# A change to a kernel

A Trainium2 kernel in raw Bass. Each change is traced through the code before it is run; then its result is given, and at the end why.

## The inputs

The reference program's inputs, by name, type and shape:

~~~text
x: float32 [6250, 64]
src: int32 [200000]
dst: int32 [200000]
edge_attr_32: float32 [200000, 32]
L0_gnn_W_int: float32 [160, 64]
L0_gnn_b_int: float32 [64]
L0_gnn_g_int: float32 [64]
L0_gnn_be_int: float32 [64]
L0_gnn_W_upd: float32 [160, 64]
L0_gnn_b_upd: float32 [64]
L0_gnn_g_upd: float32 [64]
L0_gnn_be_upd: float32 [64]
L0_gnn_g_bn: float32 [64]
L0_gnn_be_bn: float32 [64]
L1_gnn_w_l: float32 [64, 64]
L1_gnn_w_r: float32 [64, 64]
L1_gnn_b: float32 [64]
L2_gnn_nb_W: float32 [3, 64, 64]
L2_gnn_nb_b: float32 [3, 64]
L2_gnn_self_W: float32 [3, 64, 64]
L2_gnn_self_b: float32 [3, 64]
L2_gnn_att1_W: float32 [3, 128, 64]
L2_gnn_att1_b: float32 [3, 64]
L2_gnn_att2_W: float32 [3, 64, 1]
L2_gnn_att2_b: float32 [3, 1]
L3_gnn_W1: float32 [96, 64]
L3_gnn_b1: float32 [64]
L3_gnn_W2: float32 [64, 64]
L3_gnn_b2: float32 [64]
L3_gnn_gamma: float32 [64]
L3_gnn_beta: float32 [64]
~~~

## The kernel

This version passes the check below. Parts that the changes do not touch are left out, as marked.

~~~python
import concourse.bass as bass
from concourse import mybir
from contextlib import ExitStack
import numpy as np
fp32 = mybir.dt.float32
i32 = mybir.dt.int32
bf16 = mybir.dt.bfloat16
fp8 = mybir.dt.float8e4
u32 = mybir.dt.uint32
ALU = mybir.AluOpType
ACT = mybir.ActivationFunctionType
AX = mybir.AxisListType
P = 128
N = 6250
F = 64
# ... lines 16 to 28 left out
NBT = 288
CHUNKS_MAX = (E + (C - 1) * NB * NB) // C
assert (CHUNKS_MAX + (P - 1) * NB) // P + -(-(P * EC - E) // (C * P)) <= NBT
IT = NBT
BATCH = C
# ... lines 34 to 49 left out
    def __init__(self, eng, sem, per_step=0, k=None, before=0):
        self.eng, self.sem, self.n = eng, sem, before
        self.base = 0 if k is None else k * per_step
        self.last = before + per_step
# ... lines 54 to 72 left out
    def sem(self, name):
        self.sems.append(self.nc.alloc_semaphore(name=name))
        return self.sems[-1]
# ... lines 76 to 80 left out
    ctx = Stage(nc)
    return ctx, [ctx.sem(n) for n in names]
# ... lines 83 to 94 left out
        last = nc.tensor.matmul(flat[:, c:min(c + 512, flat.shape[1])], m.zeros_b[:, 0:P], m.zeros_b[:, 0:min(512, flat.shape[1] - c)],
                                start=first, stop=not first)
# ... lines 97 to 114 left out
    for it in range(first):
# ... lines 116 to 125 left out
    for it in range(first + rounds * 4, IT):
        step(it, it % 4, it // 4, it + 1 < IT, o)
def each8(eng, step, first=0):
    for it in range(first):
# ... lines 130 to 134 left out
    for it in range(first + rounds * 8, IT):
        step(it, it % 4, it // 4, it % 8, it // 8, it + 1 < IT)
def each12(eng, step, first=0, o=None, per=0):
    for it in range(first):
# ... lines 139 to 148 left out
    for it in range(first + rounds * 12, IT):
# ... lines 150 to 153 left out
    for it in range(first):
# ... lines 155 to 164 left out
    for it in range(first + rounds * 16, IT):
# ... lines 166 to 168 left out
def stage_constants(nc, m, a):
    ctx, (made, loaded, ordered) = stage(nc, ["const_made", "x_loaded", "const_order"])
    with ctx, nc.Block() as block:
        @block.sync
        def _(sp):
            sp.wait_ge(ordered, 1)
            full = NB - 1
            sp.dma_start(m.X[:, 0:full, :], a["x"][0:full * P, :].rearrange("(b p) f -> p b f", p=P)).then_inc(loaded, 16)
            sp.dma_start(m.X[0:N - full * P, full, :], a["x"][full * P:N, :]).then_inc(loaded, 16)
# ... lines 178 to 181 left out
        def _(pool):
# ... lines 183 to 190 left out
            nc.gpsimd.memset(m.valid[:], 1.0).then_inc(made, 1)
# ... lines 192 to 209 left out
        def _(dve):
            nc.vector.memset(m.X[:], 0.0).then_inc(ordered, 1)
# ... lines 212 to 237 left out
def stage_count(nc, m, a):
    ROWS = 20
    STEPS = EC // HT
    with Stage(nc) as ctx:
        def sem(n):
            return ctx.sem(f"count_{n}")
        def sb(n, s, d=fp32):
            return ctx.enter_context(nc.sbuf_tensor(f"count_{n}", s, d))
        def ps(n):
            return ctx.enter_context(nc.psum_tensor(f"count_{n}", [P, 512], fp32))
        made, loaded, cleared, flat, zeroed = (sem(n) for n in ("made", "loaded", "cleared", "flat", "zeroed"))
        order, hot, counted, chunked, before_done, turned, turned_s, total, batched, tabled, gate = (sem(n) for n in (
            "order", "hot", "counted", "chunked", "before_done", "turned", "turned_s", "total", "batched", "tabled", "gate"))
# ... lines 251 to 265 left out
        with nc.Block() as block:
# ... lines 267 to 295 left out
            def _(pe):
                def add_up(b, j, first, last):
                    pe.wait_ge(hot, b + 1)
                    pe.sem_inc(gate, 1)
                    for t in range(HT):
                        ins = nc.tensor.matmul(count_ps[0:NBK, 0:NBK], oh[:, j, :, t, 0], oh[:, j, :, t, 1],
                                               start=first and t == 0, stop=last and t == HT - 1)
                    ins.then_inc(counted, 1)
# ... lines 304 to 374 left out
def stage_place(nc, m, a):
    G = 8
# ... lines 377 to 381 left out
    ctx = Stage(nc)
    with ctx:
        def sem(n):
            return ctx.sem(f"place_{n}")
        def sb(n, s, d=fp32):
            return ctx.enter_context(nc.sbuf_tensor(f"place_{n}", s, d))
        def ps(n, s, d=fp32):
            return ctx.enter_context(nc.psum_tensor(f"place_{n}", s, d))
# ... lines 390 to 411 left out
        after = row_ps[:, 8:10, :].rearrange("p a n -> p (a n)").bitcast(fp32)
        slot = row_ps[:, 10, 0:64].bitcast(fp32).rearrange("p (t i) -> p t i", i=2)
        seventh = row_ps[:, 10, 64:96].bitcast(fp32)
        at, batch, part, there, t_batch = (row_ps[:, 11, i * 32:i * 32 + 32].bitcast(i32) if i < 4 else
                                           row_ps[:, 10, 96:128].bitcast(i32) for i in range(5))
        nothing = row_ps[:, 12, 0:32].bitcast(fp32)
# ... lines 418 to 422 left out
        blanked, hot, counted, turned, ran, ranked, found, picked, placed, order, gate = (sem(n) for n in (
            "blanked", "hot", "counted", "turned", "ran", "ranked", "found", "picked", "placed", "order", "gate"))
# ... lines 425 to 427 left out
        with nc.Block() as block:
# ... lines 429 to 547 left out
            def _(dve):
# ... lines 549 to 566 left out
                def step(g, i, s, times):
# ... lines 568 to 577 left out
                    for t in range(G):
                        last = nc.vector.scalar_tensor_tensor(out=same[:, t, :], in0=pair_row[:, i, t * P:(t + 1) * P],
                                                              scalar=pair_now[:, half, t:t + 1], in1=after,
                                                              op0=ALU.is_equal, op1=ALU.mult,
                                                              accum_out=rank[:, half * G + t:half * G + t + 1])
# ... lines 583 to 654 left out
    ctx, (order, var_sem, std_sem) = stage(nc, [f"{name}_{s}" for s in ("order", "var", "std")])
# ... lines 656 to 669 left out
    ctx, (done, taken) = stage(nc, [f"{name}_{s}" for s in ("done", "taken")])
# ... lines 671 to 694 left out
    ctx, (done, taken) = stage(nc, [f"{name}_{s}" for s in ("done", "taken")])
# ... lines 696 to 724 left out
    ctx, (order,) = stage(nc, [f"{name}_order"])
# ... lines 726 to 729 left out
def stage_parts(nc, name, x, parts, made=None):
    ctx, (order, ready, whole, rest, mid, low) = stage(nc, [f"{name}_{n}" for n in ("order", "ready", "whole", "rest", "mid", "low")])
    with ctx:
        left = ctx.enter_context(nc.sbuf_tensor(f"{name}_left", [P, 2, STEP, x.shape[2]], fp32))
        with nc.Block() as block:
            @block.vector
            def _(dve):
# ... lines 737 to 739 left out
                def last(k):
                    at = slice(k * STEP, (k + 1) * STEP)
                    dve.wait_ge(mid, k + 1)
                    nc.vector.tensor_tensor(parts[:, at, 2, :], left[:, k % 2, :, :], parts[:, at, 1, :], ALU.subtract).then_inc(low, 1)
                for k in range(NB // STEP):
# ... lines 745 to 748 left out
                    nc.vector.tensor_tensor(left[:, k % 2, :, :], x[:, at, :], parts[:, at, 0, :], ALU.subtract).then_inc(rest, 1)
# ... lines 750 to 753 left out
            def _(act):
                def middle(k):
                    act.wait_ge(rest, k + 1)
# ... lines 757 to 764 left out
def stage_product_parts(nc, m, name, turned, w, width, parts):
    ctx, (done, whole, rest, mid, low) = stage(nc, [f"{name}_{n}" for n in ("done", "whole", "rest", "mid", "low")])
    with ctx:
        ps = [ctx.enter_context(nc.psum_tensor(f"{name}_ps{j}", [P, 8, P], fp32)) for j in range(2)]
        left = ctx.enter_context(nc.sbuf_tensor(f"{name}_left", [P, 2, STEP, width], fp32))
        with nc.Block() as block:
            @block.tensor
            def _(pe):
                for k in range(NB // STEP):
                    if k >= 2:
                        pe.wait_ge(rest, k - 1)
# ... lines 776 to 780 left out
            def _(dve):
                def last(k):
                    dve.wait_ge(mid, k + 1)
                    nc.vector.tensor_tensor(parts[:, k * STEP:(k + 1) * STEP, 2, :], left[:, k % 2, :, :],
                                            parts[:, k * STEP:(k + 1) * STEP, 1, :], ALU.subtract).then_inc(low, 1)
                for k in range(NB // STEP):
# ... lines 787 to 789 left out
                    nc.vector.tensor_tensor(left[:, k % 2, :, :], ps[k % 2][:, 0:STEP, 0:width],
                                            parts[:, k * STEP:(k + 1) * STEP, 0, :], ALU.subtract).then_inc(rest, 1)
# ... lines 792 to 795 left out
            def _(act):
                def middle(k):
                    act.wait_ge(rest, k + 1)
# ... lines 799 to 813 left out
def stage_attention(nc, m, l, turned, row_part3, col_part3):
    ctx, (inner, relued, outer, biased, whole, rest, mid, low) = stage(nc, [f"att{l}_{s}" for s in (
        "inner", "relued", "outer", "biased", "whole", "rest", "mid", "low")])
    HALF = STEP * P // 2
    ROUNDS = NB // STEP
    with ctx:
        hidden_ps = [ctx.enter_context(nc.psum_tensor(f"att{l}_hid{j}", [P, 2, 512], fp32)) for j in range(2)]
        out_ps = [ctx.enter_context(nc.psum_tensor(f"att{l}_out{j}", [P, 8, 2 * F], fp32)) for j in range(2)]
        hidden = ctx.enter_context(nc.sbuf_tensor(f"att{l}_hidden", [P, 2, STEP * P], fp32))
        row_part = ctx.enter_context(nc.sbuf_tensor(f"att{l}_row", [P, 2, STEP, F], fp32))
        col_part = ctx.enter_context(nc.sbuf_tensor(f"att{l}_col", [P, 2, STEP, F], fp32))
        with nc.Block() as block:
            @block.tensor
            def _(pe):
# ... lines 828 to 835 left out
                for k in range(ROUNDS):
# ... lines 837 to 839 left out
                    if k >= 2:
                        pe.wait_ge(rest, 2 * k - 2)
# ... lines 842 to 846 left out
            def _(dve):
                def last(k):
# ... lines 849 to 851 left out
                    nc.vector.tensor_tensor(row_part3[:, at, 2, :], row_part[:, k % 2, :, :], row_part3[:, at, 1, :],
                                            ALU.subtract).then_inc(low, 1)
                for k in range(ROUNDS):
# ... lines 855 to 863 left out
                    nc.vector.tensor_tensor(col_part[:, k % 2, :, :], out_ps[k % 2][:, 0:STEP, F:2 * F], col_part3[:, at, 0, :],
                                            ALU.subtract).then_inc(rest, 1)
                    dve.wait_ge(whole, 2 * k + 2)
                    nc.vector.tensor_tensor(row_part[:, k % 2, :, :], row_part[:, k % 2, :, :], row_part3[:, at, 0, :],
                                            ALU.subtract).then_inc(rest, 1)
                last(ROUNDS - 1)
            @block.scalar
            def _(act):
# ... lines 872 to 877 left out
                def middle(k):
                    at = slice(k * STEP, (k + 1) * STEP)
                    act.wait_ge(rest, 2 * k + 1)
                    nc.scalar.copy(col_part3[:, at, 1, :], col_part[:, k % 2, :, :]).then_inc(mid, 1)
                    act.wait_ge(rest, 2 * k + 2)
# ... lines 883 to 895 left out
    ctx, (order, summed, var_sem, std_sem) = stage(nc, ["gn_order", "gn_summed", "gn_var", "gn_std"])
# ... lines 897 to 927 left out
    ctx, (order, d_sem, mean_sem, var_sem, std_sem, neg_sem, log_sem, a_order) = stage(nc, ["co_" + s for s in (
        "order", "diff", "mean", "var", "std", "neg", "log", "act_order")])
# ... lines 930 to 978 left out
def stage_conv_spread(nc, m, src3):
    W = 2 * F
    ctx = Stage(nc)
    with ctx:
        def sem(n):
            return ctx.sem(f"cs_{n}")
        def sem4(n):
            return [sem(f"{n}{i}") for i in range(4)]
        def sb(n, s, d=fp32):
            return ctx.enter_context(nc.sbuf_tensor(f"cs_{n}", s, d))
# ... lines 989 to 1000 left out
        twice = sb("twice", [P, P], bf16)
# ... lines 1002 to 1005 left out
        hot, parted, copied, turn, turned_s, spread, taken_a, taken_v, order, gate = (sem(n) for n in (
            "hot", "parted", "copied", "turn", "turned_s", "spread", "taken_a", "taken_v", "order", "gate"))
# ... lines 1008 to 1010 left out
        with nc.Block() as block:
            @block.sync
            def _(sp):
# ... lines 1014 to 1033 left out
                sp.wait_ge(bits_stored, 16 * (IT // 8))
            @block.gpsimd
            def _(pool):
                nc.gpsimd.memset(past[:], float(P * NBT)).then_inc(limits, 1)
                pool.wait_ge(limits, 1)
                def tail(it, i, k):
# ... lines 1040 to 1044 left out
                    nc.gpsimd.tensor_tensor(u[:, i, C * W + C:UW], m.spare[:, bass.ds(it, 1)], past[:], ALU.subtract).then_inc(tailed, 1)
# ... lines 1046 to 1059 left out
            def _(dve):
                dve.sem_inc(taken_v, 2)
                nc.vector.tensor_scalar(twice[:], m.ident_b[:], 2.0, None, ALU.mult).then_inc(doubled, 1)
                for i in range(4):
                    dve.sem_inc(hot_stored[i], 16)
                def prepare(it, i, k):
# ... lines 1066 to 1072 left out
                    rest, last = e4[:, i % 2, :, 1, :], e4[:, i % 2, :, 2, :]
                    nc.vector.tensor_tensor(rest, e, upper(e), ALU.subtract).then_inc(order, 1)
                    dve.wait_ge(order, it + 1)
                    dve.sem_inc(gate, 1)
                    nc.vector.tensor_tensor(last, rest, upper(rest), ALU.subtract).then_inc(parted, 1)
# ... lines 1078 to 1105 left out
                dve.wait_ge(taken_v, IT + 2)
                own_rows(nc, dve, place[:], beyond[:], m.map[:], mapped)
            @block.scalar
            def _(act):
# ... lines 1110 to 1126 left out
                def step(it, i, k, b, g, more):
# ... lines 1128 to 1135 left out
                    nc.scalar.activation(u[:, i, SPLIT * W:C * W].rearrange("p (t f) -> p t f", f=W), u_ps[i % 2][:, SPLIT:C, :],
                                         ACT.Copy, scale=0.5).then_inc(taken_a, 1)
# ... lines 1138 to 1178 left out
def stage_conv_stats(nc, m, dst3, sum_acc, square_acc):
    W = 2 * F
    ctx = Stage(nc)
    with ctx:
        def sem(n):
            return ctx.sem(f"ct_{n}")
        def sem4(n):
            return [sem(f"{n}{i}") for i in range(4)]
        def sb(n, s, d=fp32):
            return ctx.enter_context(nc.sbuf_tensor(f"ct_{n}", s, d))
# ... lines 1189 to 1199 left out
        hot, turn, turned_s, spread, valued, squared, added, totaled, gate = (sem(n) for n in (
            "hot", "turn", "turned_s", "spread", "valued", "squared", "added", "totaled", "gate"))
# ... lines 1202 to 1204 left out
        with nc.Block() as block:
# ... lines 1206 to 1224 left out
            def _(dve):
# ... lines 1226 to 1258 left out
                dve.wait_ge(totaled, IT + 3)
                nc.vector.tensor_copy(sum_acc[:], total_ps)
                nc.vector.tensor_tensor(place[:], place[:], m.spare[:], ALU.min).then_inc(limited, 1)
# ... lines 1262 to 1289 left out
            def _(pe):
# ... lines 1291 to 1312 left out
                def add_up(it, j):
                    pe.wait_ge(valued, it + 3)
                    pe.sem_inc(gate, 1)
                    nc.tensor.matmul(total_ps.rearrange("p c w -> p (c w)"), m.ident[:], v[:, j, 0:4, :].rearrange("p c w -> p (c w)"),
                                     start=False, stop=False)
                    nc.tensor.matmul(total_ps[:, 0:BATCH - 4, :].rearrange("p c w -> p (c w)"), m.ident[:],
                                     v[:, j, 4:BATCH, :].rearrange("p c w -> p (c w)"), start=False, stop=False).then_inc(totaled, 1)
# ... lines 1320 to 1324 left out
def stage_conv_messages(nc, m, dst3, scale, acc):
    W = 2 * F
    ctx = Stage(nc)
    with ctx:
        def sem(n):
            return ctx.sem(f"cm_{n}")
        def sb(n, s, d=fp32):
            return ctx.enter_context(nc.sbuf_tensor(f"cm_{n}", s, d))
# ... lines 1333 to 1343 left out
        scaled, spread, valued, gated, near, damped, softened, opened, weighed, summed, added, order, gate = (sem(n) for n in (
            "scaled", "spread", "valued", "gated", "near", "damped", "softened", "opened", "weighed", "summed", "added", "order", "gate"))
        hot_d = m.hot_d.bitcast(bf16)
        with nc.Block() as block:
            @block.sync
            def _(sp):
# ... lines 1350 to 1355 left out
                def step(it, s, i, k, more, _):
# ... lines 1357 to 1359 left out
                    if look_ahead(it, 12):
                        sp.wait_ge(weighed, it + 3)
# ... lines 1362 to 1384 left out
            def _(pe):
                def spread_in(it, i, group):
                    pe.wait_ge(staged, it + 1)
                    pe.wait_ge(turned_came[i], group * 16 + 16)
# ... lines 1389 to 1395 left out
                def step(it, s, i, k, more, _):
# ... lines 1397 to 1399 left out
                    pe.wait_ge(weighed, it + 3)
# ... lines 1401 to 1410 left out
            def _(act):
# ... lines 1412 to 1421 left out
                def damp(group, s):
                    act.wait_ge(near, group + 1)
                    act.sem_inc(gate, 1)
                    nc.scalar.activation(log[:, s, :, :, :], log[:, s, :, :, :], ACT.Exp, scale=-1.0).then_inc(damped, 1)
                def soften(group, s):
                    act.wait_ge(damped, group + 1)
# ... lines 1428 to 1433 left out
                def step(it, s, i, k, more, _):
                    group = k * 3 + s + 1
# ... lines 1436 to 1458 left out
            def _(dve):
# ... lines 1460 to 1462 left out
                dve.sem_inc(weighed, 2)
# ... lines 1464 to 1475 left out
                def open_up(it, s, i, k):
                    dve.wait_ge(softened, k * 3 + s + 1)
                    dve.sem_inc(gate, 1)
                    n = s * 4 + i
                    nc.vector.scalar_tensor_tensor(out=v[:, n, :, F:W], in0=v[:, n, :, F:W], scalar=0.0,
                                                   in1=log[:, s, i, :, :], op0=ALU.max, op1=ALU.add).then_inc(opened, 1)
                def weigh(it, s, i, k):
# ... lines 1483 to 1487 left out
                    nc.vector.tensor_tensor(message[:, i % 2, :, :], v[:, n, :, 0:F], v[:, n, :, F:W], ALU.mult).then_inc(weighed, 1)
# ... lines 1489 to 1515 left out
def stage_pack_spread(nc, m, name, turned_dram, table, parts, out, bits_dram):
    ctx = Stage(nc)
    with ctx:
        def sem(n):
            return ctx.sem(f"{name}_{n}")
        def sb(n, s, d=fp32):
            return ctx.enter_context(nc.sbuf_tensor(f"{name}_{n}", s, d))
# ... lines 1523 to 1531 left out
        spread, taken, chosen, packed, gate = (sem(n) for n in ("spread", "taken", "chosen", "packed", "gate"))
        words = turned[:].rearrange("p s i t n -> p (s i) (t n)").bitcast(u32)
        with nc.Block() as block:
            @block.sync
            def _(sp):
# ... lines 1537 to 1554 left out
                for h in range(2):
                    sp.wait_ge(bits_stored[h], 16 * (IT // 16))
# ... lines 1557 to 1606 left out
def stage_spread(nc, m, name, bits_dram, table, parts, out):
    ctx = Stage(nc)
    with ctx:
        def sem(n):
            return ctx.sem(f"{name}_{n}")
        def sb(n, s, d=fp32):
            return ctx.enter_context(nc.sbuf_tensor(f"{name}_{n}", s, d))
# ... lines 1614 to 1619 left out
        unpacked, staged, spread, taken, gate = (sem(n) for n in ("unpacked", "staged", "spread", "taken", "gate"))
        words = turned[:].rearrange("p i t n -> p i (t n)").bitcast(u32)
        with nc.Block() as block:
            @block.sync
            def _(sp):
                def load(group, h):
                    sp.dma_start(bits[:, h:h + 1, :], bits_dram[:, bass.ds(group, 1), :]).then_inc(bits_came[h], 16)
# ... lines 1627 to 1667 left out
            def _(act):
                act.sem_inc(taken, 4)
                def step(it, s, i, h, b, k, more):
# ... lines 1671 to 1674 left out
                    nc.scalar.activation(rows[:, s, i, :, :], rows_ps[i][:], ACT.Copy, scale=0.5).then_inc(taken, 1)
                each16(act, step, first=16)
def stage_mlp_spread(nc, m, parts):
    ctx = Stage(nc)
    with ctx:
        def sem(n):
            return ctx.sem(f"ms_{n}")
        def sb(n, s, d=fp32):
            return ctx.enter_context(nc.sbuf_tensor(f"ms_{n}", s, d))
# ... lines 1684 to 1688 left out
        rows_ps = [ctx.enter_context(nc.psum_tensor(f"ms_rows_ps{i}", [P, 8, F], fp32))[:, 0:BATCH, :] for i in range(4)]
        bits_came = [sem(f"bits_came{h}") for h in range(2)]
        e_came, written = [sem(f"e_came{s}") for s in range(4)], [sem(f"written{s}") for s in range(4)]
        unpacked, staged, spread, taken, gate = (sem(n) for n in ("unpacked", "staged", "spread", "taken", "gate"))
        words = turned[:].rearrange("p i t n -> p i (t n)").bitcast(u32)
        with nc.Block() as block:
            @block.sync
            def _(sp):
                def load_bits(group, h):
                    sp.dma_start(bits[:, h:h + 1, :], m.bits_s[:, bass.ds(group, 1), :]).then_inc(bits_came[h], 16)
# ... lines 1699 to 1751 left out
            def _(act):
                act.sem_inc(taken, 4)
                def step(it, s, i, h, b, k, more):
                    act.wait_ge(spread, it + 5)
                    if i == 0 and (not isinstance(it, int) or it > 15):
# ... lines 1757 to 1764 left out
def stage_sum(nc, m, name, acc, degree):
    ctx = Stage(nc)
    with ctx:
        def sem(n):
            return ctx.sem(f"{name}_{n}")
        def sb(n, s, d=fp32):
            return ctx.enter_context(nc.sbuf_tensor(f"{name}_{n}", s, d))
# ... lines 1772 to 1778 left out
        place, bank = sb("place", [1, P * QR], i32), sb("bank", [1, P * QR])
        sums = ctx.enter_context(nc.psum_tensor(f"{name}_sums_ps", [P, 7, 512], fp32))
        warm = ctx.enter_context(nc.psum_tensor(f"{name}_warm_ps", [P, 512], fp32))
        flat = sums[:].rearrange("p b f -> p (b f)")
        came, rows_came = [sem(f"came{n}") for n in range(12)], [sem(f"rows_came{n}") for n in range(12)]
        indexed, halved, parted, summed, order, tabled, gate = (sem(n) for n in ("indexed", "halved", "parted", "summed", "order", "tabled", "gate"))
        table_rows = m.cols_all.rearrange("p n w -> (p n) w")
        with nc.Block() as block:
# ... lines 1787 to 1798 left out
            def _(act):
                def next_indices(it, s):
                    nc.scalar.copy(index[:, s * 4:(s + 1) * 4], m.map_d[:, bass.ds(it, 4)]).then_inc(indexed, 1)
                def step(it, s, i, k, more, _):
                    if i == 0 and look_ahead(it, 8):
                        if s > 0:
                            act.wait_ge(rows_came[s * 4 - 1], k * 16 + 16)
                        elif not isinstance(it, int) or it > 0:
# ... lines 1807 to 1813 left out
            def _(pool):
                def step(it, s, i, k, more, _):
                    if i == 0:
                        pool.wait_ge(indexed, k * 3 + s + 1)
                    if not isinstance(it, int) or it > 11:
# ... lines 1819 to 1824 left out
            def _(dve):
                o = Order(dve, order)
                def first_low(it, n, k):
# ... lines 1828 to 1830 left out
                    nc.vector.tensor_tensor(low[:, n % 4, :], rows[:, n, :], upper(rows[:, n, :]), ALU.subtract).then_inc(halved, 1)
                def step(it, s, i, k, more, order):
# ... lines 1833 to 1837 left out
                    nc.vector.tensor_tensor(lowest[:, i, :, 0:F], low[:, i, :].rearrange("p (t f) -> p t f", f=F),
                                            upper(low[:, i, :].rearrange("p (t f) -> p t f", f=F)), ALU.subtract).then_inc(parted, 1)
# ... lines 1840 to 1842 left out
                o.then(nc.vector.tensor_scalar(bank[:], bank[:], WHOLE, WHOLE, ALU.add, ALU.subtract))
# ... lines 1844 to 1849 left out
                dve.wait_ge(summed, IT + 5)
# ... lines 1851 to 1876 left out
def stage_masks(nc, m, l, row_part3, mask, rowsum):
    name = f"mask{l}"
    OCT = 8 * BATCH
    OCTS = IT // 8
    ctx = Stage(nc)
    with ctx:
        def sem(n):
            return ctx.sem(f"{name}_{n}")
        def sb(n, s, d=fp32):
            return ctx.enter_context(nc.sbuf_tensor(f"{name}_{n}", s, d))
        bits = sb("bits", [P, 2, WORDS], u32)
        turned = sb("turned", [P, 16, BATCH, P], fp8)
        words = turned[:].rearrange("p i t n -> p i (t n)").bitcast(u32)
# ... lines 1890 to 1907 stand in the diff
        unpacked, doubled = sem("unpacked"), sem("doubled")
        indexed, own, both, laid, hid, logits, opened, masked, summed, order, gate = (sem(n) for n in (
            "indexed", "own", "both", "laid", "hid", "logits", "opened", "masked", "summed", "order", "gate"))
        widened, weighed = sem("widened"), sem("weighed")
        table = m.cols_all.rearrange("p n w -> (p n) w")
        with nc.Block() as block:
            @block.sync
            def _(sp):
                def load(group, h):
                    sp.dma_start(bits[:, h:h + 1, :], m.bits_s[:, bass.ds(group, 1), :]).then_inc(bits_came[h], 16)
                def load_hot(group, h):
                    sp.dma_start(onehot[:, h, :, :, :].rearrange("p i t n -> p (i t n)").bitcast(fp32).rearrange("p (b w) -> p b w", b=8),
                                 m.hot_s[:, bass.ds(group * 8, 8), :]).then_inc(hot_came[h], 16)
                def step(it, s, i, h, b, k, more):
# ... lines 1922 to 1924 left out
                    if b == 2 and (not isinstance(it, int) or it > 31):
# ... lines 1926 to 1932 left out
                for group in range(OCTS - 2, OCTS):
                    sp.wait_ge(summed, group - 1)
                    load_hot(group, group % 2)
# ... lines 1936 to 1946 left out
                                                     compute_op=ALU.add).then_inc(arrived[n], 16)
                    else:
                        nc.gpsimd.indirect_dma_start(cols[:, n, :], None, table,
                                                     bass.IndirectOffsetOnAxis(index[:, n:n + 1], 0)).then_inc(arrived[n], 16)
                each16(pool, step)
            @block.scalar
            def _(act):
                blocks = Blocks(nc, act, m.table_s)
                def stage_own(it, n):
                    block = blocks.of(it, n % 4)
                    nc.scalar.copy(now[:, n, :, :], row_part3[:, bass.ds(block[0], 1), :, :]
# ... lines 1958 to 1971 stand in the diff
                        nc.scalar.copy(index[:, n:n + 4], m.map[:, bass.ds(it, 4)]).then_inc(indexed, 1)
                    if b == 5 and (not isinstance(it, int) or it > 15):
                        open_up(k * 2 + h - 2, h)
                    if n % 2:
                        act.wait_ge(own, k * 8 + n // 2 + 1)
                        act.sem_inc(gate, 1)
                        nc.scalar.activation(cols[:, n, :], own_ps[n // 2 % 2].rearrange("p c f -> p (c f)"),
                                             ACT.Copy, scale=0.5).then_inc(laid, 1)
                act.sem_inc(laid, 2)
                nc.scalar.activation(first[:], m.att2_b[:, l:l + 1], ACT.Sigmoid)
# ... lines 1982 to 1989 stand in the diff
                add_zeros(nc, m, sums, True)
                pe.wait_ge(doubled, 1)
                def collect(group, h, k):
                    pe.wait_ge(hot_came[h], k * 16 + 16)
                    pe.wait_ge(masked, group + 1)
                    pe.sem_inc(gate, 1)
                    for q in range(8):
                        blocks = quads.of(group * 8 + q, q % 4)
                        for t in range(BATCH):
                            last = nc.tensor.matmul(block_of(sums, blocks[0]), onehot[:, h, q, t, :], mask3[:, h, q * BATCH + t, :],
                                                    start=False, stop=False)
# ... lines 2001 to 2011 left out
                def both_parts(it, n, k):
# ... lines 2013 to 2015 left out
                    pe.wait_ge(hid, it + 9)
                    pe.wait_ge(arrived[n], k * 16 + 16)
                    pe.sem_inc(gate, 1)
                    nc.tensor.matmul(to.rearrange("p c f -> p (c f)"), twice[:], cols[:, n, :], start=True, stop=False)
# ... lines 2020 to 2024 left out
                def step(it, s, i, h, b, k, more):
# ... lines 2026 to 2030 left out
                    if b == 4 and (not isinstance(it, int) or it > 23):
# ... lines 2032 to 2035 left out
                for group in range(OCTS - 3, OCTS):
                    collect(group, group % 2, group // 2)
                add_zeros(nc, m, sums, False).then_inc(summed, 1)
            @block.vector
            def _(dve):
                o = Order(dve, order)
                nc.vector.tensor_scalar(twice[:], m.ident[:], 2.0, None, ALU.mult).then_inc(doubled, 1)
                o.then(nc.vector.tensor_scalar(half_att2[:], m.att2[:, l, :], 0.5, None, ALU.mult))
                o.then(nc.vector.tensor_copy(att2, m.att2[:, l, :]))
                o.then(nc.vector.memset(gamma[:], GAMMA))
                dve.sem_inc(hid, 16)
                dve.sem_inc(logits, 1)
# ... lines 2048 to 2053 left out
                def weigh(group, h, part):
                    here, q = mask[:, bass.ds(group * OCT, OCT)], mask3[:, h, :, :]
                    if part == 0:
                        dve.wait_ge(widened, group + 1)
                        dve.sem_inc(gate, 1)
                        nc.vector.tensor_scalar(here, logit[:, h, :], 1.0, None, ALU.min).then_inc(weighed, 1)
                        return
                    dve.wait_ge(weighed, group * 4 + part)
                    if part == 1 and (not isinstance(group, int) or group > 1):
                        dve.wait_ge(summed, group - 1)
                    dve.sem_inc(gate, 1)
# ... lines 2065 to 2083 stand in the diff
                                                   op0=ALU.max, op1=ALU.mult).then_inc(hid, 1)
                    if look_ahead(it, 12):
                        unpack(it + 12, (n + 12) % 16, (h + 1) % 2 if b < 4 else h, (b + 4) % 8, k + h if b < 4 else k + 1)
                    if b < 4 and (not isinstance(it, int) or it > 15):
                        weigh(k * 2 + h - 2, h, b + 1)
                    if b == 7 and (not isinstance(it, int) or it > 7):
                        weigh(k * 2 + h - 1, (h + 1) % 2, 0)
# ... lines 2091 to 2097 stand in the diff
                for part in range(1, 5):
                    weigh(OCTS - 2, 0, part)
                for part in range(5):
                    weigh(OCTS - 1, 1, part)
                dve.wait_ge(summed, OCTS + 1)
                nc.vector.tensor_copy(rowsum, sums)
def stage_hop(nc, m, name, mask, acc):
    ctx = Stage(nc)
    with ctx:
        def sem(n):
            return ctx.sem(f"{name}_{n}")
        def sb(n, s, d=fp32):
            return ctx.enter_context(nc.sbuf_tensor(f"{name}_{n}", s, d))
# ... lines 2111 to 2114 left out
        sums = ctx.enter_context(nc.psum_tensor(f"{name}_sums_ps", [P, 56, F], fp32))
        warm = ctx.enter_context(nc.psum_tensor(f"{name}_warm_ps", [P, 512], fp32))
        came, arrived = [sem(f"came{n}") for n in range(12)], [sem(f"arrived{n}") for n in range(12)]
        indexed, weighted, seventh, halved, parted, summed, gate = (sem(n) for n in (
            "indexed", "weighted", "seventh", "halved", "parted", "summed", "gate"))
        table = m.cols_all.rearrange("p n w -> (p n) w")
        with nc.Block() as block:
# ... lines 2122 to 2133 left out
            def _(pool):
                def step(it, s, i, k, more, _):
# ... lines 2136 to 2138 left out
                    if not isinstance(it, int) or it > 11:
# ... lines 2140 to 2145 left out
            def _(act):
                def next_indices(it, s):
                    nc.scalar.copy(index[:, s * 4:(s + 1) * 4], m.map[:, bass.ds(it, 4)]).then_inc(indexed, 1)
                def step(it, s, i, k, more, _):
# ... lines 2150 to 2154 left out
                    for t in range(BATCH - 1):
                        last = nc.scalar.activation(parts[:, i, 0, t * F:(t + 1) * F], x[:, s * 4 + i, t, :], ACT.Copy,
# ... lines 2157 to 2163 left out
            def _(dve):
# ... lines 2165 to 2171 left out
                def step(it, s, i, k, more, _):
                    whole, rest, last = (parts[:, i, q, :] for q in range(3))
# ... lines 2174 to 2176 left out
                    nc.vector.tensor_tensor(rest, whole, upper(whole), ALU.subtract).then_inc(halved, 1)
# ... lines 2178 to 2182 left out
                    nc.vector.tensor_tensor(last, rest, upper(rest), ALU.subtract).then_inc(parted, 1)
                scale_seventh(0, 0, 0)
                each12(dve, step)
                dve.wait_ge(summed, IT + 5)
# ... lines 2187 to 2204 left out
def build(nc, a, out):
    m = Net()
    top = ExitStack()
    with top:
        def sb(n, s, d=fp32, ctx=top):
            return ctx.enter_context(nc.sbuf_tensor(n, s, d))
        def dram(n, s, d=fp32):
            return nc.dram_tensor(n, s, d).ap()
        m.X, m.H = sb("X", [P, NB, F]), sb("H", [P, NB, F])
# ... lines 2214 to 2216 left out
        m.valid, m.zeros_b = sb("valid", [P, P]), sb("zeros_b", [P, 512], bf16)
# ... lines 2218 to 2222 left out
        m.att2, m.att2_b = sb("att2", [P, LAYERS, F]), sb("att2_b", [P, LAYERS])
# ... lines 2224 to 2226 left out
        m.spare = sb("spare", [P, NBT])
# ... lines 2228 to 2233 left out
        m.bits_s, m.bits_d = (dram(n, [P, IT // 8, WORDS], u32) for n in ("bits_s", "bits_d"))
        m.e_turned = dram("e_turned", [P, NBT, C * P // 2])
        with ExitStack() as sort:
            m.before, m.after = sb("before", [P, P], ctx=sort), sb("after", [P, P], ctx=sort)
# ... lines 2238 to 2248 left out
        with ExitStack() as conv:
            scale, shift = sb("bn_scale", [P, 2 * F], ctx=conv), sb("bn_shift", [P, 2 * F], ctx=conv)
            node3 = sb("node3", [P, NB, 3, 2 * F], bf16, conv)
            with ExitStack() as kept:
                part_dst = sb("part_dst", [P, NB, 2 * F], ctx=kept)
                stage_norm(nc, m, "n0", m.X[:], m.H[:])
# ... lines 2255 to 2273 left out
        stage_norm(nc, m, "n1", m.X[:], m.H[:])
# ... lines 2275 to 2284 left out
        with ExitStack() as sage:
# ... lines 2286 to 2288 left out
            stage_product(nc, m, "p2", [(turned_m, m.w_l[:]), (turned_h, m.w_r[:])], m.X[:], F, plus=m.X[:])
        stage_norm(nc, m, "n2", m.X[:], m.H[:])
# ... lines 2291 to 2331 left out
def stage_degree(nc, m, l, rowsum, inv_root, x, scaled3):
    ctx, (order, rooted, ready, made, whole, rest, mid) = stage(nc, [f"deg{l}_{s}" for s in (
        "order", "rooted", "ready", "made", "whole", "rest", "mid")])
    with ctx:
        scaled = ctx.enter_context(nc.sbuf_tensor(f"deg{l}_scaled", [P, NB, F], fp32))
        with nc.Block() as block:
            @block.vector
            def _(dve):
# ... lines 2340 to 2352 left out
                for k in range(NB // STEP):
                    at = slice(k * STEP, (k + 1) * STEP)
                    dve.wait_ge(whole, k + 1)
                    nc.vector.tensor_tensor(scaled[:, at, :], scaled[:, at, :], scaled3[:, at, 0, :], ALU.subtract).then_inc(rest, 1)
# ... lines 2357 to 2360 left out
            def _(act):
                act.wait_ge(ready, 1)
                nc.scalar.activation(inv_root[:], inv_root[:], ACT.Sqrt).then_inc(rooted, 1)
                def middle(k):
                    at = slice(k * STEP, (k + 1) * STEP)
                    act.wait_ge(rest, k + 1)
# ... lines 2367 to 2374 left out
def stage_last_norm(nc, m, inverse, out):
    ctx, (order, var_sem, std_sem, ready, stored) = stage(nc, ["ln_" + s for s in ("order", "var", "std", "ready", "stored")])
    with ctx:
        stat = ctx.enter_context(nc.sbuf_tensor("ln_stat", [P, 2, NB], fp32))
        square = ctx.enter_context(nc.sbuf_tensor("ln_sq", [P, NB, F], fp32))
        with nc.Block() as block:
            @block.vector
            def _(dve):
# ... lines 2383 to 2388 left out
                nc.vector.tensor_tensor(m.H[:], m.H[:], m.X[:], ALU.add).then_inc(ready, 1)
# ... lines 2390 to 2420 left out
~~~

## The check

Each version is built for the chip and then run in the instruction-level simulator with its race detector on. The run must end, and the outputs must be finite and agree with the reference within bounds. A version can fail by a data race, a semaphore race, a deadlock, NaN or inf, wrong values, a read of memory that it has not written, or a refusal by the build. The simulator fills memory that was never written with NaN and refuses most reads of bytes that still belong to an earlier tile. The race detector takes semaphore waits and drains, with what follows from them, as order. Queue order serves between TensorE's matmuls and transposes, except in the row-tile case below; on another engine it does not order a compute instruction's write after an earlier compute instruction's read, whatever the distance. It also counts as data races, when nothing orders them, two engines on one PSUM bank and 32-partition quadrant, reads included; two matmuls from different row tiles of one tiling mode into one bank and quadrant; and two Pool instructions in which different Q7 cores both read or both write the same 16 partitions, the cores being counted from each operand's start partition. A wait on an engine's compute instruction covers its earlier compute instructions. Most reads of SBUF or PSUM bytes last written under another tensor's name are refused, padding included.

## Change 1, to the kernel above

~~~diff
--- before.py
+++ after.py
@@ -1890,18 +1890,21 @@
         onehot = sb("onehot", [P, 2, 8, BATCH, P], bf16)
         cols = sb("cols", [P, 16, C * F])
         index = sb("index", [P, 16], i32)
-        hidden = sb("hidden", [P, 2, 2 * BATCH, F])
+        hidden = sb("hidden", [P, 4, 2 * BATCH, F])
+        BY_ACT = 3
+        ADDED = BATCH - BY_ACT
+        accumulated = sem("accumulated")
         logit = sb("logit", [P, 2, OCT])
-        rest = sb("rest", [P, OCT])
+        rest = m.spare[:, 0:OCT]
         gamma = sb("gamma", [P, 1])
         now = sb("now", [P, 16, 3, F], bf16)
         staged = sem("staged")
         mask3 = sb("mask3", [P, 2, OCT, 3], bf16)
         first = sb("first", [P, 1])
-        twice, half_att2 = sb("twice", [P, P]), sb("half_att2", [P, F])
+        twice, half_att2 = m.valid, sb("half_att2", [P, F])
         own_ps, both_ps = ([ctx.enter_context(nc.psum_tensor(f"{name}_{n}_ps{j}", [P, 8, F], fp32))[:, 0:BATCH, :] for j in range(w)]
                            for n, w in (("own", 2), ("both", 4)))
-        att2 = ctx.enter_context(nc.psum_tensor(f"{name}_att2_ps", [P, 512], fp32))[:, 0:F]
+        att2, spent = (x[:, i * F:(i + 1) * F] for x in [ctx.enter_context(nc.psum_tensor(f"{name}_att2_ps", [P, 512], fp32))] for i in range(2))
         sums = ctx.enter_context(nc.psum_tensor(f"{name}_sums_ps", [P, 512], fp32))[:, 0:3 * NB].rearrange("p (b c) -> p b c", c=3)
         bits_came, hot_came = [sem(f"bits_came{h}") for h in range(2)], [sem(f"hot_came{h}") for h in range(2)]
         arrived = [sem(f"arrived{n}") for n in range(16)]
@@ -1958,14 +1961,24 @@
                                    .rearrange("p a q f -> p (a q) f")).then_inc(staged, 1)
                 def open_up(group, h):
                     act.wait_ge(logits, group * 4 + 5)
+                    act.wait_ge(accumulated, group * 8 + 8)
                     act.sem_inc(gate, 1)
                     nc.scalar.activation(logit[:, h, :], logit[:, h, :], ACT.Sigmoid, bias=m.att2_b[:, l:l + 1]).then_inc(opened, 1)
                     act.wait_ge(opened, group + 1)
                     nc.scalar.activation(logit[:, h, :], logit[:, h, :], ACT.Relu, scale=ZETA - GAMMA, bias=gamma[:, 0:1]).then_inc(widened, 1)
+                def add_up(it, n):
+                    act.wait_ge(hid, it + 17)
+                    act.sem_inc(gate, 1)
+                    for t in range(ADDED, BATCH):
+                        last = nc.scalar.activation(spent, hidden[:, n // 2 % 4, n % 2 * BATCH + t, :], ACT.Copy,
+                                                    accum_out=logit[:, n // 8, n % 8 * BATCH + t:n % 8 * BATCH + t + 1])
+                    last.then_inc(accumulated, 1)
                 def step(it, s, i, h, b, k, more):
                     n = s * 4 + i
                     act.wait_ge(hid, it + 5)
                     act.sem_inc(gate, 1)
+                    if not isinstance(it, int) or it > 11:
+                        add_up(it - 12, (n + 4) % 16)
                     if look_ahead(it, 4):
                         stage_own(it + 4, (n + 4) % 16)
                     if i == 0:
@@ -1982,8 +1995,12 @@
                 for n in range(4):
                     stage_own(n, n)
                 each16(act, step, first=32)
-                for group in range(OCTS - 2, OCTS):
-                    open_up(group, group % 2)
+                for it in range(IT - 12, IT - 8):
+                    add_up(it, it % 16)
+                open_up(OCTS - 2, 0)
+                for it in range(IT - 8, IT):
+                    add_up(it, it % 16)
+                open_up(OCTS - 1, 1)
             @block.tensor
             def _(pe):
                 quads = Blocks(nc, pe, m.table_s)
@@ -2065,19 +2082,20 @@
                     if part == 1:
                         nc.vector.tensor_copy(q[:, :, 0], here).then_inc(weighed, 1)
                     elif part == 2:
-                        nc.vector.tensor_tensor(rest[:], here, q[:, :, 0], ALU.subtract).then_inc(weighed, 1)
+                        nc.vector.tensor_tensor(rest, here, q[:, :, 0], ALU.subtract).then_inc(weighed, 1)
                     elif part == 3:
-                        nc.vector.tensor_copy(q[:, :, 1], rest[:]).then_inc(weighed, 1)
+                        nc.vector.tensor_copy(q[:, :, 1], rest).then_inc(weighed, 1)
                     else:
-                        nc.vector.tensor_tensor(q[:, :, 2], rest[:], q[:, :, 1], ALU.subtract).then_inc(masked, 1)
+                        nc.vector.tensor_tensor(q[:, :, 2], rest, q[:, :, 1], ALU.subtract).then_inc(masked, 1)
                 def step(it, s, i, h, b, k, more):
-                    n, j, r = s * 4 + i, i % 2, i // 2
+                    n, j, r = s * 4 + i, i % 2, (s * 4 + i) // 2 % 4
                     if j:
                         dve.wait_ge(arrived[n], k * 16 + 16)
                     else:
                         dve.wait_ge(both, k * 8 + n // 2 + 1)
-                        if not isinstance(it, int) or it > 3:
-                            dve.wait_ge(logits, k * 8 + n // 2)
+                        if not isinstance(it, int) or it > 7:
+                            dve.wait_ge(logits, k * 8 + n // 2 - 2)
+                            dve.wait_ge(accumulated, it - 6)
                     dve.sem_inc(gate, 1)
                     part, att = (cols[:, n, :].rearrange("p (c f) -> p c f", f=F), att2) if j else (both_ps[n // 2 % 4], half_att2[:])
                     nc.vector.scalar_tensor_tensor(out=hidden[:, r, j * BATCH:(j + 1) * BATCH, :], in0=part, scalar=0.0, in1=b2(att, BATCH),
@@ -2091,7 +2109,9 @@
                     if j:
                         dve.wait_ge(hid, it + 17)
                         dve.sem_inc(gate, 1)
-                        nc.vector.tensor_reduce(logit[:, h, (b - 1) * BATCH:(b + 1) * BATCH], hidden[:, r, :, :], AX.X, ALU.add).then_inc(logits, 1)
+                        nc.vector.tensor_reduce(logit[:, h, (b - 1) * BATCH:(b + 1) * BATCH].rearrange("p (a c) -> p a c", c=BATCH)[:, :, 0:ADDED],
+                                                hidden[:, r, :, :].rearrange("p (a c) f -> p a c f", c=BATCH)[:, :, 0:ADDED, :],
+                                                AX.X, ALU.add).then_inc(logits, 1)
                 for x in range(12):
                     unpack(x, x, x // 8, x % 8, 0)
                 each16(dve, step, first=32)
~~~

### Trace

1. Hunks in order.
 - Buffers: `hidden` goes from 2 to 4 slots. `BY_ACT = 3`, `ADDED` and the semaphore `accumulated` are new. `rest` becomes `m.spare[:, 0:OCT]` and `twice` becomes `m.valid`. `att2` and the new `spent` are both cut from the one tensor `att2_ps`.
 - ScalarE: `open_up` gains a wait on `accumulated`. `add_up` is new and writes `spent` and `logit`. It is called in `step` for it - 12.
 - ScalarE tail: `add_up` and `open_up` are interleaved.
 - VectorE: `rest` loses its `[:]`. `r` cycles over 4, and the slot waits change.
 - VectorE: `tensor_reduce` covers only the first `ADDED` columns of each half.

2. Shapes. C is defined in left-out lines. `seventh` and the 8-wide PSUM tiles cut to `0:BATCH` suggest 7, so BATCH = 7, OCT = 56, ADDED = 4. The reduce output is `[P, 2, 4]` and its input `[P, 2, 4, 64]`, reduced over X, so shapes agree. `add_up` fills t = 4, 5, 6 at `n % 8 * BATCH + t`. For n = 9 that is columns 11 to 13 of half 1, while the reduce at b = 1 writes 0..3 and 7..10. The columns are disjoint and together complete.

3. Does the hidden slot get reused too early? Pair p uses slot p % 4. At it = 8 (p = 4, slot 0) the waits are `logits` >= 4 - 2 + ... = 0*8 + 8//2 + 0 - 2 = 2 and `accumulated` >= 2. `logits` starts at 1, so 2 means pair 0 is reduced; `accumulated` 2 means steps 0 and 1 are summed. At it = 286 (k = 17, n = 14) it waits for 141, meaning pairs 0..139, and `accumulated` >= 280, steps 0..279. Pair 143 needs pair 139, steps 278 and 279. The slot is protected by both waits.

4. Does `add_up` read finished data? `hid` starts at 16 with `dve.sem_inc(hid, 16)` and rises once a step, so `act.wait_ge(hid, it + 17)` means VectorE step `it` is done. At ScalarE step 12, `add_up(0, 4)` would be wrong if n were 0; here n = 12, and `(12 + 4) % 16` = 0, which is right. Its slot is 0 // 2 % 4 = 0. At it = 13 the call is `add_up(1, 1)`, slot 0, second half. In the tail, `add_up(276, 4)` to `add_up(279, 7)`, then `add_up(280, 8)` to `add_up(287, 15)`. The count reaches 288, and `open_up(35, 1)` needs 35*8 + 8 = 288. Met.

5. Can `open_up` stall on its new wait? At it = 8g + 5 it opens group g - 2 and needs `accumulated` >= 8g - 8, that is steps up to 8g - 9. ScalarE has by then issued `add_up` up to 8g - 7, in front of it on its own queue. Only the VectorE progress already demanded is needed. No cycle here.

6. Can VectorE and ScalarE wait on each other? VectorE at even step d needs `add_up(d - 7)`, issued in ScalarE step d + 5, whose own wait is `hid` >= d + 10, step d - 7 done. That pair is consistent. ScalarE steps up to d + 4 also need `own` from TensorE, whose step body is partly left out (2020 to 2035); nothing printed closes a cycle.

7. Who touches the bank of `att2_ps`? The tensor is `[P, 512]` fp32, 2 KiB per partition, one whole bank. `att2` is columns 0..63 and `spent` columns 64..127 of that same bank, on all 128 partitions. The total is 2 + 4 + 1 + 1 = 8 banks, so it is a bank of its own but shared by these two slices. The generator yields two access patterns, legal as operands; ScalarE may write fp32 to PSUM.
 VectorE reads it at every odd step: `att = ... att2 if j`, passed as `in1=b2(att, BATCH)`. ScalarE writes it three times per `add_up`: `nc.scalar.activation(spent, hidden[...], ACT.Copy, accum_out=...)`. The Trainium skill's PSUM page says two engines on one bank and 32-partition quadrant collide even at disjoint columns, so disjoint slices do not help. What matters is whether a wait separates them.

8. Take `add_up(0)` in ScalarE step 12. Its waits are `hid` >= 17 in both the step head and `add_up`; those order it after VectorE step 0 only. VectorE steps 1, 3 and 5 read `att2`. Is any of them before it? That would need `hid` >= 18 or more, or a `logits`, `own` or `arrived` value carrying it. Earlier ScalarE steps wait on `own` for step 11, which needs `staged` and earlier `laid` work, none of it printed as depending on step 5 of VectorE. Is any of them after it? Step 5 waits `arrived[5]`, produced after ScalarE's `laid` of step 5, long before ScalarE step 12. The even steps 2, 4 and 6 carry no `accumulated` wait, since `it > 7` is false; step 8 waits `accumulated` >= 2 and is the first one held.

9. A middle trip: m = 100, ScalarE step 112 waits `hid` >= 117, VectorE step 100. VectorE step 101 is odd and reads `att2`; it waits only for `arrived[5]`, and its predecessor step 100 waited `accumulated` >= 94, `add_up(93)`. Step 102 waits for 96, `add_up(95)`. The first step that must follow `add_up(100)` is 108. Steps 101, 103, 105 are unordered against the writes of `spent`. The suspicion stands: the added waits protect `hidden` and `logit`, not this bank. The reads and writes recur on nearly every trip.

10. Remaining places. Three Copies in one `add_up` write the same `spent` bytes with no wait between them. VectorE's `tensor_copy(att2, ...)` is before any `hid` increment, so it precedes ScalarE's writes.

11. `logit` reuse: group g + 2 columns are written by ScalarE only after VectorE's matching step, which follows the `weigh` of group g. Closed by `act.wait_ge(hid, it + 17)`.

12. `rest` on `m.spare`: part 2 writes it before part 3 reads, with `weighed` waits between. Whether a later stage still needs `m.spare` or the ones of `m.valid` (`memset(m.valid[:], 1.0)`, now overwritten by twice the identity) lies in left-out lines; a later reader would give wrong values. SBUF growth: `hidden` adds 2*14*64*4 = 7168 bytes, offset partly by `rest` and `twice`; the total cannot be formed.

13. Weighing. The bank shared by `att2` reads on VectorE and `spent` writes on ScalarE has no ordering wait from the first `add_up` on, and the check counts that as a data race. The lost `m.valid` content is only possible and would show later. The forecast is a data race as a PSUM bank conflict inside the masks stage.

Verdict before the run: it fails with a data race (chance of passing: 6 in 100).

### Result

The version failed with a data race.

~~~text
PsumBankConflict: PSUM bank conflict (core 0): Activation WRITE(mask0_att2_ps) and the earlier DVE READ(mask0_att2_ps) both use PSUM bank 6, partitions 0-31, and nothing orders them: the earlier instruction is DVE instruction #10060 and engine Activation is only synchronized with DVE instructions through #10053.
Prior Instruction I-19822 : DVE TensorScalarPtr out=[dt.float32@mask0_hidden_set+1344:[[3584, 128], [1, 448]]] in=[dt.float32@mask0_cols_set+1344:[[7168, 128], [1, 448]], 0, dt.float32@mask0_att2_ps_set:[[512, 128], [0, 7], [1, 64]]] op0=AluOpType.max reverse0=False op1=AluOpType.mult reverse1=False apply_transpose=False is_tensor_scalar_addr=False is_scalar_tensor_tensor=True is_tensor_tensor_scan=False negate_second_output=False  update:S[mask0_hid]++1
Current Instruction I-15876 : ACT Activation out=[dt.float32@mask0_att2_ps_set+64:[[512, 128], [1, 64]], dt.float32@mask0_logit_set+4:[[112, 128], [1, 1]]] in=[dt.float32@mask0_hidden_set+256:[[3584, 128], [1, 64]], 0, 1, 0] func=ActivationFunctionType.Copy 
~~~

## Trying a fix

Steps 7 to 9 found this: `hidden_set+1344` and `cols_set+1344` place the DVE read of `att2` (#10060) in step 3, while `logit_set+4` is `add_up(0)` at t = 4, synchronized only through #10053. The repair must move the unused Copy output out of bank 6.

~~~diff
--- before.py
+++ after.py
@@ -1905,5 +1905,5 @@
         own_ps, both_ps = ([ctx.enter_context(nc.psum_tensor(f"{name}_{n}_ps{j}", [P, 8, F], fp32))[:, 0:BATCH, :] for j in range(w)]
                            for n, w in (("own", 2), ("both", 4)))
-        att2, spent = (x[:, i * F:(i + 1) * F] for x in [ctx.enter_context(nc.psum_tensor(f"{name}_att2_ps", [P, 512], fp32))] for i in range(2))
+        att2 = ctx.enter_context(nc.psum_tensor(f"{name}_att2_ps", [P, 512], fp32))[:, 0:F]
         sums = ctx.enter_context(nc.psum_tensor(f"{name}_sums_ps", [P, 512], fp32))[:, 0:3 * NB].rearrange("p (b c) -> p b c", c=3)
         bits_came, hot_came = [sem(f"bits_came{h}") for h in range(2)], [sem(f"hot_came{h}") for h in range(2)]
@@ -1971,5 +1971,6 @@
                     act.sem_inc(gate, 1)
                     for t in range(ADDED, BATCH):
-                        last = nc.scalar.activation(spent, hidden[:, n // 2 % 4, n % 2 * BATCH + t, :], ACT.Copy,
+                        here = hidden[:, n // 2 % 4, n % 2 * BATCH + t, :]
+                        last = nc.scalar.activation(here, here, ACT.Copy,
                                                     accum_out=logit[:, n // 8, n % 8 * BATCH + t:n % 8 * BATCH + t + 1])
                     last.then_inc(accumulated, 1)
~~~

Each Copy now writes back the row it read, so ScalarE leaves bank 6 and no SBUF is added. The `hid` wait follows the row's write, `tensor_reduce` reads only rows below `ADDED`, and the `accumulated` wait precedes slot reuse. Risks are interleaved rows judged as overlapping, which the `logit` columns already run, and faults the race hid: a later reader of `m.valid` or `m.spare`, or a stall through left-out lines. Passing is likely. Chance of passing: 82 in 100.

The patched version passed the check.

The run confirms that no conflict is left that the check sees, and that neither a stall nor wrong values lay hidden behind it; the patched version was not run on a chip. The patch cures the fault without adding a wait. It gives up only the throwaway PSUM output: the summed rows of `hidden` are rewritten in place, and the split of the reduction stays. The try's "must" is too strong: the rule would also be met by moving `att2` out of that bank, or by waits that order every pair of these accesses.

## Why change 1 failed

The deciding rule is in the Trainium skill's PSUM page: two engines on one bank and 32-partition quadrant need an order, even at disjoint columns. Before the change the printed lines used the bank of `att2` on VectorE alone, so no wait between two engines was needed there.

A chip would be harmed when the accesses overlap: the page reports `PSUM_COLLISION` and mostly wrong data for colliding readers.

The trace in hindsight. Steps 7 and 8 decided it: one shared bank, and `hid` >= 17 covering only VectorE step 0. Step 8 lists the very step whose read the message shows.

BATCH = 7 in step 2 was inferred from printed names and shapes, since the definition of C is left out; the `[0, 7]` and the row of 3584 = 4\*14\*64 in the message confirm it. In step 9 the claim that steps 101, 103 and 105 are unordered rests partly on left-out TensorE waits; the message shows only one pair. Step 12's doubts about `m.spare`, `m.valid` and SBUF space are settled for the check, since the patched version keeps the changes to `rest`, `twice` and `hidden` and passes.

To carry over. When a change gives another engine a new access to PSUM, be it only a throwaway output, check who else reads or writes the same 32-partition quadrants of that bank, at any columns, and whether waits order each pair of those accesses one way or the other.
